# Gating of the row-gather ring: slot opening between the SP and Pool queues in `open_stream`, `stream_rows` and `gather`

A Trainium2 kernel in raw Bass, reviewed for correctness before it was run.

## The reference

~~~python
import numpy as np
import jax
import jax.numpy as jnp
def _softmax(x, axis=-1):
    return jax.nn.softmax(x, axis=axis)
def _gelu(x):
    return jax.nn.gelu(x, approximate=True)
def _silu(x):
    return jax.nn.silu(x)
def _sigmoid(x):
    return jax.nn.sigmoid(x)
def _layernorm(x, axis=-1, eps=1e-05):
    m = jnp.mean(x, axis=axis, keepdims=True)
    v = jnp.var(x, axis=axis, keepdims=True)
    return (x - m) / jnp.sqrt(v + eps)
def _scatter_add(tgt, idx, src, axis=0):
    return tgt.at[idx].add(src)
def _segment_sum(src, seg, n):
    return jax.ops.segment_sum(src, seg, n)
kernel_name = 'mk_gnn_preln_d2_gnn_r16_8c8140'
def setup_inputs(seed: int=0):
    np.random.seed(seed)
    _w = jnp.asarray
    def _rec_inputs():
        import jax
        import jax.numpy as jnp
        _gk = jax.random.key(seed)
        x = -0.0003713 + 1 * jax.random.normal(jax.random.fold_in(_gk, 1), (6250, 128), jnp.float32)
        src = jax.random.randint(jax.random.fold_in(_gk, 2), (200000,), 0, 6250, jnp.int32)
        dst = jnp.minimum((6250 * jax.random.uniform(jax.random.fold_in(_gk, 3), (200000,)) ** 2.0).astype(jnp.int32), 99999)
        _o = jnp.argsort(dst, stable=True)
        src = src[_o]
        dst = dst[_o]
        edge_attr_16 = 0.000312547 + 1.00004 * jax.random.normal(jax.random.fold_in(_gk, 12), (200000, 16), jnp.float32)
        return (x, src, dst, edge_attr_16)
    x, src, dst, edge_attr_16 = _rec_inputs()
    def _L0_gnn_setup():
        import jax, jax.numpy as jnp
        import numpy as np
        import math
        N = 6250
        E = 62500
        D = 128
        ED = 16
        L = 5
        MID = 3
        ALPHA = 0.2
        THETA = 0.2
        NEG_SLOPE_ATT = 0.2
        def _gat_layer(x, src, dst, ea, W, We, a_src, a_dst, a_edge, b, n):
            h = x @ W
            e = ea @ We
            s = (h @ a_src)[src] + (h @ a_dst)[dst] + e @ a_edge
            s = jax.nn.leaky_relu(s, NEG_SLOPE_ATT)
            smax = jax.ops.segment_max(s, dst, num_segments=n)
            ex = jnp.exp(s - jax.lax.stop_gradient(smax)[dst])
            denom = jax.ops.segment_sum(ex, dst, num_segments=n)
            alpha = ex / denom[dst]
            out = jax.ops.segment_sum(h[src] * alpha[:, None], dst, num_segments=n)
            return out + b
        def _forward(x, edge_index, edge_attr, Ws, Wes, a_srcs, a_dsts, a_edges, biases, mid_ws):
            n = x.shape[0]
            src0, dst0 = (edge_index[0], edge_index[1])
            deg = jax.ops.segment_sum(jnp.ones_like(dst0, dtype=x.dtype), dst0, num_segments=n)
            loop_attr = jax.ops.segment_sum(edge_attr, dst0, num_segments=n) / jnp.clip(deg, 1.0)[:, None]
            loops = jnp.arange(n, dtype=src0.dtype)
            src = jnp.concatenate([src0, loops])
            dst = jnp.concatenate([dst0, loops])
            ea = jnp.concatenate([edge_attr, loop_attr], axis=0)
            x0 = _gat_layer(x, src, dst, ea, Ws[0], Wes[0], a_srcs[0], a_dsts[0], a_edges[0], biases[0], n)
            h = x0
            for i in range(MID):
                c = _gat_layer(h, src, dst, ea, Ws[i + 1], Wes[i + 1], a_srcs[i + 1], a_dsts[i + 1], a_edges[i + 1], biases[i + 1], n)
                beta = math.log(THETA / (i + 1) + 1.0)
                h = (1.0 - ALPHA) * c + ALPHA * x0
                h = (1.0 - beta) * h + beta * (h @ mid_ws[i])
                h = jax.nn.leaky_relu(h, 0.01)
            return _gat_layer(h, src, dst, ea, Ws[L - 1], Wes[L - 1], a_srcs[L - 1], a_dsts[L - 1], a_edges[L - 1], biases[L - 1], n)
        key = jax.random.key(seed)
        ks = jax.random.split(key, 10)
        s = 1.0 / np.sqrt(D)
        se = 1.0 / np.sqrt(ED)
        return {'x': jax.random.normal(ks[0], (N, D), jnp.float32), 'edge_index': jax.random.randint(ks[1], (2, E), 0, N, dtype=jnp.int64), 'edge_attr': jax.random.normal(ks[2], (E, ED), jnp.float32), 'Ws': jax.random.normal(ks[3], (L, D, D), jnp.float32) * s, 'Wes': jax.random.normal(ks[4], (L, ED, D), jnp.float32) * se, 'a_srcs': jax.random.normal(ks[5], (L, D), jnp.float32) * s, 'a_dsts': jax.random.normal(ks[6], (L, D), jnp.float32) * s, 'a_edges': jax.random.normal(ks[7], (L, D), jnp.float32) * s, 'biases': jnp.zeros((L, D), jnp.float32), 'mid_ws': jax.random.normal(ks[8], (MID, D, D), jnp.float32) * s}
    _L0_gnn_all = _L0_gnn_setup()
    _L0_gnn_in = {k: v for k, v in _L0_gnn_all.items() if k in ('Ws', 'Wes', 'a_srcs', 'a_dsts', 'a_edges', 'biases', 'mid_ws')}
    del _L0_gnn_all
    def _L1_gnn_setup():
        import jax, jax.numpy as jnp
        import numpy as np
        N, E, C = (6250, 100000, 128)
        EPS = 1e-05
        def _bn(x, g, b):
            mu = jnp.mean(x, axis=0)
            var = jnp.mean((x - mu) ** 2, axis=0)
            return g * (x - mu) * jax.lax.rsqrt(var + EPS) + b
        key = jax.random.key(seed)
        ks = jax.random.split(key, 8)
        s = 1.0 / np.sqrt(C)
        return {'h': jax.random.normal(ks[0], (N, C), jnp.float32), 'src': jax.random.randint(ks[1], (E,), 0, N, jnp.int32), 'dst': jax.random.randint(ks[2], (E,), 0, N, jnp.int32), 'theta_w': jax.random.normal(ks[3], (C, C), jnp.float32) * s, 'phi_w': jax.random.normal(ks[4], (C, C), jnp.float32) * s, 'fc1_w': jax.random.normal(ks[5], (C, C), jnp.float32) * s, 'bn0_g': jnp.ones((C,), jnp.float32), 'bn0_b': jnp.zeros((C,), jnp.float32), 'bn1_g': jnp.ones((C,), jnp.float32), 'bn1_b': jnp.zeros((C,), jnp.float32)}
    _L1_gnn_all = _L1_gnn_setup()
    _L1_gnn_in = {k: v for k, v in _L1_gnn_all.items() if k in ('theta_w', 'phi_w', 'fc1_w', 'bn0_g', 'bn0_b', 'bn1_g', 'bn1_b')}
    del _L1_gnn_all
    return {'x': x, 'src': src, 'dst': dst, 'edge_attr_16': edge_attr_16, 'L0_gnn_Ws': _L0_gnn_in['Ws'], 'L0_gnn_Wes': _L0_gnn_in['Wes'], 'L0_gnn_a_srcs': _L0_gnn_in['a_srcs'], 'L0_gnn_a_dsts': _L0_gnn_in['a_dsts'], 'L0_gnn_a_edges': _L0_gnn_in['a_edges'], 'L0_gnn_biases': _L0_gnn_in['biases'], 'L0_gnn_mid_ws': _L0_gnn_in['mid_ws'], 'L1_gnn_theta_w': _L1_gnn_in['theta_w'], 'L1_gnn_phi_w': _L1_gnn_in['phi_w'], 'L1_gnn_fc1_w': _L1_gnn_in['fc1_w'], 'L1_gnn_bn0_g': _L1_gnn_in['bn0_g'], 'L1_gnn_bn0_b': _L1_gnn_in['bn0_b'], 'L1_gnn_bn1_g': _L1_gnn_in['bn1_g'], 'L1_gnn_bn1_b': _L1_gnn_in['bn1_b']}
def reference(x, src, dst, edge_attr_16, L0_gnn_Ws, L0_gnn_Wes, L0_gnn_a_srcs, L0_gnn_a_dsts, L0_gnn_a_edges, L0_gnn_biases, L0_gnn_mid_ws, L1_gnn_theta_w, L1_gnn_phi_w, L1_gnn_fc1_w, L1_gnn_bn0_g, L1_gnn_bn0_b, L1_gnn_bn1_g, L1_gnn_bn1_b):
    import jax
    import jax.numpy as jnp
    def _L0_gnn_ref(x, edge_index, edge_attr, Ws, Wes, a_srcs, a_dsts, a_edges, biases, mid_ws):
        import jax, jax.numpy as jnp
        import numpy as np
        import math
        N = 6250
        E = 62500
        D = 128
        ED = 16
        L = 5
        MID = 3
        ALPHA = 0.2
        THETA = 0.2
        NEG_SLOPE_ATT = 0.2
        def _gat_layer(x, src, dst, ea, W, We, a_src, a_dst, a_edge, b, n):
            h = x @ W
            e = ea @ We
            s = (h @ a_src)[src] + (h @ a_dst)[dst] + e @ a_edge
            s = jax.nn.leaky_relu(s, NEG_SLOPE_ATT)
            smax = jax.ops.segment_max(s, dst, num_segments=n)
            ex = jnp.exp(s - jax.lax.stop_gradient(smax)[dst])
            denom = jax.ops.segment_sum(ex, dst, num_segments=n)
            alpha = ex / denom[dst]
            out = jax.ops.segment_sum(h[src] * alpha[:, None], dst, num_segments=n)
            return out + b
        def _forward(x, edge_index, edge_attr, Ws, Wes, a_srcs, a_dsts, a_edges, biases, mid_ws):
            n = x.shape[0]
            src0, dst0 = (edge_index[0], edge_index[1])
            deg = jax.ops.segment_sum(jnp.ones_like(dst0, dtype=x.dtype), dst0, num_segments=n)
            loop_attr = jax.ops.segment_sum(edge_attr, dst0, num_segments=n) / jnp.clip(deg, 1.0)[:, None]
            loops = jnp.arange(n, dtype=src0.dtype)
            src = jnp.concatenate([src0, loops])
            dst = jnp.concatenate([dst0, loops])
            ea = jnp.concatenate([edge_attr, loop_attr], axis=0)
            x0 = _gat_layer(x, src, dst, ea, Ws[0], Wes[0], a_srcs[0], a_dsts[0], a_edges[0], biases[0], n)
            h = x0
            for i in range(MID):
                c = _gat_layer(h, src, dst, ea, Ws[i + 1], Wes[i + 1], a_srcs[i + 1], a_dsts[i + 1], a_edges[i + 1], biases[i + 1], n)
                beta = math.log(THETA / (i + 1) + 1.0)
                h = (1.0 - ALPHA) * c + ALPHA * x0
                h = (1.0 - beta) * h + beta * (h @ mid_ws[i])
                h = jax.nn.leaky_relu(h, 0.01)
            return _gat_layer(h, src, dst, ea, Ws[L - 1], Wes[L - 1], a_srcs[L - 1], a_dsts[L - 1], a_edges[L - 1], biases[L - 1], n)
        return _forward(x, edge_index, edge_attr, Ws, Wes, a_srcs, a_dsts, a_edges, biases, mid_ws)
    def _L1_gnn_ref(h, src, dst, theta_w, phi_w, fc1_w, bn0_g, bn0_b, bn1_g, bn1_b):
        import jax, jax.numpy as jnp
        import numpy as np
        N, E, C = (6250, 100000, 128)
        EPS = 1e-05
        def _bn(x, g, b):
            mu = jnp.mean(x, axis=0)
            var = jnp.mean((x - mu) ** 2, axis=0)
            return g * (x - mu) * jax.lax.rsqrt(var + EPS) + b
        n = h.shape[0]
        x_src = h[src]
        x_dst = h[dst]
        e = (x_dst - x_src) @ theta_w.T + x_src @ phi_w.T
        e = jax.nn.relu(_bn(e, bn0_g, bn0_b))
        e = e @ fc1_w.T
        e = jax.nn.relu(_bn(e, bn1_g, bn1_b))
        agg = jax.ops.segment_sum(e, dst, num_segments=n)
        cnt = jax.ops.segment_sum(jnp.ones((e.shape[0],), e.dtype), dst, num_segments=n)
        x = agg / jnp.maximum(cnt, 1.0)[:, None]
        return jax.nn.relu(x + h)
    edge_index = jnp.stack([src, dst])
    h = jnp.maximum(_layernorm(x, axis=-1), 0.0)
    x = x + _L0_gnn_ref(h, edge_index, edge_attr_16, L0_gnn_Ws, L0_gnn_Wes, L0_gnn_a_srcs, L0_gnn_a_dsts, L0_gnn_a_edges, L0_gnn_biases, L0_gnn_mid_ws)
    h = jnp.maximum(_layernorm(x, axis=-1), 0.0)
    x = x + _L1_gnn_ref(h, src, dst, L1_gnn_theta_w, L1_gnn_phi_w, L1_gnn_fc1_w, L1_gnn_bn0_g, L1_gnn_bn0_b, L1_gnn_bn1_g, L1_gnn_bn1_b)
    return x
_drawn_inputs = setup_inputs
def setup_inputs(seed=0):
    import zlib
    import numpy as np
    out = dict(_drawn_inputs(seed))
    spreads = {'L0_gnn_biases': (0.0, 0.1),
     'L1_gnn_bn0_g': (1.0, 0.2),
     'L1_gnn_bn0_b': (0.0, 0.601),
     'L1_gnn_bn1_g': (1.0, 0.2),
     'L1_gnn_bn1_b': (0.0, 0.281)}
    factors = {'edge_attr_16': 8.0,
     'L0_gnn_Wes': 8.0,
     'L0_gnn_a_srcs': 8.0,
     'L0_gnn_a_dsts': 8.0,
     'L0_gnn_a_edges': 8.0,
     'L0_gnn_mid_ws': 6.345}
    for name, (base, spread) in spreads.items():
        noise = np.random.default_rng([zlib.crc32(name.encode()), seed]).standard_normal(out[name].shape)
        drawn = base * np.exp(spread * noise) if base else spread * noise
        out[name] = jnp.asarray(drawn.astype(out[name].dtype))
    for name, factor in factors.items():
        out[name] = (out[name] * factor).astype(out[name].dtype)
    return out
~~~

## The kernel before

This version passed the check below.

Parts that the change does not touch are left out, as marked.

~~~python
import math
from contextlib import ExitStack
import numpy as np
import concourse.bass as bass
from concourse import mybir
ALU = mybir.AluOpType
ACT = mybir.ActivationFunctionType
AX = mybir.AxisListType
F32 = mybir.dt.float32
BF16 = mybir.dt.bfloat16
I32 = mybir.dt.int32
U32 = mybir.dt.uint32
P = 128
G = 4
GE = G * P
RING = 16
TURN = 2 * RING
UN = 8
AHEAD = 16
NO_NODE = 1 << 14
BIG = 2.0 ** 100
NO_MAX = 1e20
ATT_SLOPE, OUT_SLOPE = 0.2, 0.01
ALPHA, THETA = 0.2, 0.2
EPS = 1e-5
# ... lines 26 to 32 left out
def at(i):
    return slice(i, i + 1) if isinstance(i, int) else bass.ds(i, 1)
def span(start, size):
    return slice(start, start + size) if isinstance(start, int) else bass.ds(start, size)
def past(i, n):
    return i >= n if isinstance(i, int) else True
def software_pipeline(eng, n, unroll, stages, begin=None):
    low, high = min(o for o, _ in stages), max(o for o, _ in stages)
    first = -(-(unroll - low) // unroll)
# ... lines 42 to 90 left out
def gnn_kernel(nc, x, src, dst, edge_attr_16, Ws, Wes, a_srcs, a_dsts, a_edges, biases, mid_ws,
               theta_w, phi_w, fc1_w, bn0_g, bn0_b, bn1_g, bn1_b, out):
    N, C = x.shape
    E = src.shape[0]
    ED = edge_attr_16.shape[1]
    L = Ws.shape[0]
    assert C == P and L == 5
    NB = -(-N // P)
    TAIL = N - (NB - 1) * P
    BATCH = 8
    NQ = -(-E // GE)
    LAST = E - (NQ - 1) * GE
    NG = -(-(NQ + NB - 1) // UN) * UN
    NGP = 4
    NR = NGP * P
    PREP = NG - NB + 1
    ROWS = 456
    NBATCH = NG // UN
    TILES = UN * G
    LOOK, VALUES, TURNED, ADDED = 11, 9, 10, 2
    NTURN = -(-NQ // RING)
    USES = [len(range(k, NQ, RING)) for k in range(RING)]
    HALVES = [len(range(h, NTURN, 2)) for h in range(2)]
    QT = -(-NQ // NGP)
    EP = max(p for p in range(1, P + 1) if E % p == 0)
    ET = E // EP
    CH = 32
    CQ = 8
    NCH = NQ // CQ
    TC = P // ED
    HW = L + 1
# ... lines 122 to 124 left out
    TW = P + 3
    TABLE_PARTS = max(p for p in range(1, 9) if NB % p == 0)
    PB = NB // TABLE_PARTS
    LANE_BITS = 7
    QUAD_BITS = 9
    assert 1 << QUAD_BITS == GE and RING & (RING - 1) == 0
    betas = [math.log(THETA / (i + 1) + 1.0) for i in range(mid_ws.shape[0])]
    src_dram = nc.dram_tensor("sources_by_quad", [NTURN * RING * GE], I32, kind="Internal").ap()
    lane_dram = nc.dram_tensor("ends_by_lane", [E, 2], F32, kind="Internal").ap()
    lane_attr_dram = nc.dram_tensor("attributes_by_lane", [E, ED], F32, kind="Internal").ap()
    sorted_dram = nc.dram_tensor("ends_by_node", [E, 2], F32, kind="Internal").ap()
    sorted_attr_dram = nc.dram_tensor("attributes_by_node", [E, ED], F32, kind="Internal").ap()
    row_dram = nc.dram_tensor("group_table", [NR, 6], I32, kind="Internal").ap()
    done_dram = nc.dram_tensor("groups_done", [NR], I32, kind="Internal").ap()
    base_dram = nc.dram_tensor("group_bases", [NR], F32, kind="Internal").ap()
    fresh_dram = nc.dram_tensor("group_opens_quad", [NR], F32, kind="Internal").ap()
    order_dram = nc.dram_tensor("blocks_by_last_group", [NR], I32, kind="Internal").ap()
    tables = [nc.dram_tensor(f"node_table{i}", [NB * P, TW], F32, kind="Internal").ap() for i in range(2)]
    e0_dram = nc.dram_tensor("edge_features", [P, NQ * GE], F32, kind="Internal").ap()
# ... lines 144 to 146 left out
    with ctx:
        def sb(name, shape, dt=F32):
            return ctx.enter_context(nc.sbuf_tensor(name, shape, dt))
        def sem(name):
            return ctx.enter_context(nc.semaphore(name))
# ... lines 152 to 198 left out
        bank = [ctx.enter_context(nc.psum_tensor(f"bank{i}", [P, 512], F32)) for i in range(8)]
# ... lines 200 to 253 left out
        FLAGS_AT = NGP * GE
        PREV_AT = 2 * ET + 14 * P
# ... lines 256 to 383 left out
        rows_kept = sem("rows_kept")
        waited = {e: sem(f"waited_{e}") for e in ("dve", "pool", "sp", "act", "pe")}
        bn_act = sem("bn_act")
        bn_pe = sem("bn_pe")
# ... lines 388 to 403 left out
        out_stored = sem("out_stored")
        def stand_alone(eng, name):
            eng.sem_inc(waited[name], 1)
        IN_RANGE = "the tables' entries are counts of quads and blocks, clamped where they are made"
        def group_words(eng, r, low, high, waited_against=False):
            _, words = nc.values_load_multi_w_load_instructions(
                group_rows[0:1, at(r), low:high].rearrange("a g w -> a (g w)"), engines=(eng.engine,),
                min_val=0, max_val=NQ - 1, skip_runtime_bounds_check_because=None if waited_against else IN_RANGE)
            return [nc.s_assert_within(w, min_val=0, max_val=n - 1, skip_runtime_bounds_check_because=IN_RANGE)
                    for w, n in zip(words, (NB, NQ, RING, NB, NB, RING)[low:high])]
# ... lines 414 to 442 left out
        with nc.Block() as block:
# ... lines 444 to 453 left out
            @block.gpsimd
            def _(pool):
                c = Chain(pool, pool_chain)
                c.link(nc.gpsimd.memset(x0[:, NB - 1, :], 0.0))
# ... lines 458 to 557 left out
        LANDED = 16 * 3
# ... lines 559 to 579 left out
        CHUNKS, KEY_LOADS = ET // CH, 5
        SCATTERS = 32 * CH
        PASS_LINKS = 7 + 3 * P
# ... lines 583 to 607 left out
        def make_slots(dve, n):
            c = Chain(dve, slot_chain, n * PASS_LINKS)
            if n:
                dve.wait_ge(all_scattered, n)
                dve.wait_ge(loaded, 16 * (len(loads) + n * KEY_LOADS))
                c.link(nc.vector.tensor_single_scalar(tmp_i, tmp_i, LANE_BITS, op=ALU.arith_shift_right))
            else:
                c.link(nc.vector.tensor_single_scalar(tmp_i, dst_i, P - 1, op=ALU.bitwise_and))
            c.link(nc.vector.tensor_copy(keys_f, tmp_i))
            with dve.Fori(0, P) as b:
                Chain(dve, slot_count, b + n * P).link(
                    nc.vector.tensor_scalar(out=hit_f, in0=keys_f, scalar1=lane_row[0:EP, at(b)], scalar2=None,
                                            op0=ALU.is_equal, op1=ALU.add, accum_out=bin_count[0:EP, at(b)]))
                stand_alone(dve, "dve")
            dve.wait_ge(slot_counted, n + 1)
            c.link(nc.vector.tensor_copy(bin_total, bank[6][:, P:2 * P]))
# ... lines 624 to 627 left out
            with dve.Fori(0, P) as b:
# ... lines 629 to 631 left out
                c.link(nc.vector.tensor_tensor_scan(run_f, hit_i, hit_i, bin_starts[0:EP, at(b)], ALU.add, ALU.bypass))
                stand_alone(dve, "dve")
                c.link(nc.vector.copy_predicated(slot_f, hit_i, run_f))
                stand_alone(dve, "dve")
            def place(i, k, turn):
                if past(i, 2):
                    dve.wait_ge(scattered[k], SCATTERS * (turn + n * (CHUNKS // 2)))
                    stand_alone(dve, "dve")
                nc.vector.tensor_copy(slot_ring[:, k, :], slot_f[:, span(i * CH, CH)]).then_inc(chunk_made, 1)
            software_pipeline(dve, CHUNKS, 2, [(0, place)])
        def count_slots(pe, n):
            pe.wait_ge(slot_count, (n + 1) * P)
            nc.tensor.matmul(bank[6][:, 0:P], before[0:EP, :], bin_count[0:EP, :], start=True, stop=True)
            nc.tensor.matmul(bank[6][:, P:2 * P], ones[0:EP, :], bin_count[0:EP, :], start=True, stop=True)\
                .then_inc(slot_counted, 1)
        def scatter_all(pool, n):
            _, _, _, ends_to, attributes_to = by_pass[n]
            def scatter(i, k, turn):
                pool.wait_ge(chunk_made, i + (n * CHUNKS + 1))
                pool.wait_ge(chunk_landed[k], LANDED * (turn + (n * (CHUNKS // 2) + 1)))
                stand_alone(pool, "pool")
                for t in range(CH):
                    nc.gpsimd.indirect_dma_start(
                        ends_to, bass.IndirectOffsetOnAxis(ap=slot_ring[:, k, t:t + 1], axis=0),
                        chunk[:, k, t, :], None).then_inc(scattered[k], 16)
                    nc.gpsimd.indirect_dma_start(
                        attributes_to, bass.IndirectOffsetOnAxis(ap=slot_ring[:, k, t:t + 1], axis=0),
                        chunk_attr[:, k, t, :], None).then_inc(scattered[k], 16)
            software_pipeline(pool, CHUNKS, 2, [(0, scatter)])
            for k in range(2):
                pool.wait_ge(scattered[k], SCATTERS * (CHUNKS // 2) * (n + 1))
            pool.sem_inc(all_scattered, 1)
        with nc.Block() as block:
            @block.sync
            def _(sp):
                unordered = sp.value_load(flag[0:1, 0:1], min_val=0, max_val=1)
                with sp.If(unordered == 0):
                    load_quad_dst(sp, dst, False)
# ... lines 670 to 677 left out
            def _(dve):
                unordered = dve.value_load(flag[0:1, 0:1], min_val=0, max_val=1)
                with dve.If(unordered == 1):
                    for n in range(2):
                        make_slots(dve, n)
            @block.tensor
            def _(pe):
                unordered = pe.value_load(flag[0:1, 0:1], min_val=0, max_val=1)
                with pe.If(unordered == 1):
                    for n in range(2):
                        count_slots(pe, n)
            @block.gpsimd
            def _(pool):
                unordered = pool.value_load(flag[0:1, 0:1], min_val=0, max_val=1)
                with pool.If(unordered == 1):
                    for n in range(2):
                        scatter_all(pool, n)
        hp, hp_t, part, own = (node_ring[:, i, :, :] for i in range(4))
        def prepare_rows(block, call, sources, turned, weights, evacuate, table):
# ... lines 697 to 699 left out
            def _(sp):
                to, of = table
                for part_no in range(TABLE_PARTS):
                    blocks = slice(part_no * PB, (part_no + 1) * PB)
                    sp.wait_ge(rows_copied, n0 + (part_no + 1) * PB)
                    stand_alone(sp, "sp")
                    sp.dma_start(to[:, blocks, :], of[:, blocks, :]).then_inc(table_stored, 16)
                sp.wait_ge(table_stored, 16 * TABLE_PARTS * (call + 1))
                stand_alone(sp, "sp")
            @block.vector
            def _(dve):
                software_pipeline(dve, NB, 2, sources(dve))
            @block.tensor
            def _(pe):
# ... lines 714 to 718 left out
                def project(i, k, turn):
# ... lines 720 to 722 left out
                    nc.tensor.matmul(bank[4 + k][:, 0:width], hp_t[:, k, :], weights, start=True, stop=True)\
                        .then_inc(rows_made, 1)
                software_pipeline(pe, NB, 2, [(0, turn_rows), (-1, project)])
            @block.scalar
            def _(act):
# ... lines 728 to 732 left out
                def copy_rows(i, k, turn):
                    act.wait_ge(rows_made, n0 + i + 1)
                    evacuate(i, bank[4 + k][:, 0:width]).then_inc(rows_copied, 1)
                software_pipeline(act, NB, 2, [(0, copy_turned), (-1, copy_rows)])
        LN_LINKS = 8
        def normalise(block, call, rows_in):
# ... lines 739 to 747 left out
                c.link(nc.vector.tensor_add(ln_mv[:, :, 0], mean_e, mean_o))
                c.link(nc.vector.tensor_sub(half_gap, mean_e, mean_o))
                c.link(nc.vector.tensor_scalar(out=ln_mv[:, :, 0], in0=ln_mv[:, :, 0], scalar1=0.5, scalar2=None,
                                               op0=ALU.mult))
                c.link(nc.vector.tensor_mul(half_gap, half_gap, half_gap))
                c.link(nc.vector.tensor_add(sq_e, sq_e, sq_o))
                c.link(nc.vector.scalar_tensor_tensor(out=sq_e, in0=half_gap, scalar=C / 4.0, in1=sq_e,
                                                      op0=ALU.mult, op1=ALU.add))
                dve.wait_ge(ln_act, call + 1)
                c.link(nc.vector.reciprocal(ln_mv[:, :, 1], ln_stat[:, :, 3]))
                c.link(nc.vector.tensor_mul(ln_mv[:, :, 1], ln_mv[:, :, 1], real_rows[:, :]))
            @block.scalar
            def _(act):
                act.wait_ge(ln_chain, call * LN_LINKS + 6)
                nc.scalar.activation(ln_stat[:, :, 3], ln_stat[:, :, 2], ACT.Sqrt, bias=eps_col[:, :], scale=1.0 / C)\
                    .then_inc(ln_act, 1)
        def block_of(t, b):
            return t[:, at(b), :].rearrange("p a c -> p (a c)")
        def rows_of(t, b):
            return t[:, at(b), 1:P + 1].rearrange("p a c -> p (a c)")
        def norm_rows(call):
            def sources(dve):
                def make(i, k, turn):
                    if past(i, 2):
                        dve.wait_ge(src_transposed, call * NB + i - 1)
                    nc.vector.tensor_scalar(out=hp[:, k, :], in0=block_of(x0, i), scalar1=ln_mv[:, at(i), 0],
                                            scalar2=ln_mv[:, at(i), 1], op0=ALU.subtract, op1=ALU.mult)\
                        .then_inc(src_made, 1)
                return [(0, make)]
            return sources
        def relu_turned(to, of):
            return nc.scalar.activation(to, of, ACT.Relu)
        def biased_turned(to, of):
            return nc.scalar.activation(to, of, ACT.Identity, bias=bias_cols[:, 0:1])
        def to_hx(i, product):
            return nc.scalar.activation(hx[:, at(i), 1:TW].rearrange("p a c -> p (a c)"), product, ACT.Copy)
        def to_acc(i, product):
            return nc.scalar.activation(acc[:, at(i), 1:TW].rearrange("p a c -> p (a c)"), product, ACT.Copy)
        hx_table = (tab_blocks[0], hx)
        acc_table = (tab_blocks[1][:, :, 1:TW], acc[:, :, 1:TW])
        def load_first_turns(sp):
            for half in range(2):
                sp.dma_start(idx[:, half, :, :], idx_turns[half], allow_slow_non_contiguous=True).then_inc(idx_landed[half], 16)
        def open_stream(sp):
            load_first_turns(sp)
            sp.sem_inc(slots_open, RING)
        def stream_rows(block, layer):
            q0 = layer * NQ
            @block.sync
            def _(sp):
                def load_idx(i, k, turn):
                    if k % RING == 0 and past(i, TURN):
                        half = k // RING
                        sp.dma_start(idx[:, half, :, :], idx_turns[at(turn * 2 + half)].rearrange("t p s q -> (t p) s q"),
                                     allow_slow_non_contiguous=True)\
                            .then_inc(idx_landed[half], 16)
                def relay(i, k, turn):
                    s = k % RING
                    sp.wait_ge(rows_landed[s], 16 * G * (layer * USES[s] + turn * 2 + (k // RING + 1)))
                    sp.sem_inc(quads_ready, 1)
                def open_slot(i, k, turn):
                    if past(i, RING):
                        groups = sp.value_load(done_of[0:1, at(i - RING)], min_val=1, max_val=NG)
                        sp.wait_ge(slot_free, groups + layer * NG)
                        sp.sem_inc(slots_open, 1)
                software_pipeline(sp, NQ, TURN, [(12, load_idx), (0, relay), (3, open_slot)])
                if 1 <= layer < L:
                    load_first_turns(sp)
                    sp.wait_ge(slot_free, (layer + 1) * NG)
                    sp.sem_inc(slots_open, RING)
                if layer == L - 1:
                    sp.dma_start(fresh_of, fresh_dram.rearrange("(a g) -> a g", a=1)[:, 0:NG].broadcast_to([P, NG]))\
                        .then_inc(fresh_landed, 16)
                    for part_no in range(TABLE_PARTS):
                        blocks_of = slice(part_no * PB, (part_no + 1) * PB)
                        sp.wait_ge(v_scaled, part_no + 1)
                        sp.dma_start(tab_blocks[L % 2][:, blocks_of, 1:P + 1], acc[:, blocks_of, 1:P + 1])\
                            .then_inc(table_stored, 16)
            @block.gpsimd
            def _(pool):
                if layer == L:
                    pool.wait_ge(table_stored, 16 * TABLE_PARTS * 3)
                elif layer > 1:
                    pool.wait_ge(rows_stored, 16 * NB * (layer - 1))
                def gather(i, k, turn):
                    half, s = k // RING, k % RING
                    if s == 0:
                        pool.wait_ge(idx_landed[half], 16 * (layer * HALVES[half] + turn + 1))
                    pool.wait_ge(slots_open, q0 + i + 1)
                    stand_alone(pool, "pool")
                    for q in range(G):
                        nc.gpsimd.indirect_dma_start(
                            rows[:, s, q * TW:(q + 1) * TW], None, tables[layer % 2],
                            bass.IndirectOffsetOnAxis(ap=idx[:, half, s, q:q + 1].bitcast(U32), axis=0))\
                            .then_inc(rows_landed[s], 16)
                software_pipeline(pool, NQ, TURN, [(0, gather)])
        def words_of(slot, word):
            return rows[:, at(slot), :].rearrange("p a (q w) -> p (a q) w", w=TW)[:, :, word]
        def quad_dst(quad):
            return dst_of[:, at(quad), :].rearrange("p a (q b) -> p (a q) b", b=1).broadcast_to([P, G, P])
        def base_of(i):
            return group_base[:, at(i)]
        lanes_by_tile = lane_row[:, :].rearrange("p (a c) -> p a c", a=1).broadcast_to([P, G, P])
        START_LINKS = 9
        TILE_LINKS, CARRY_LINKS, SHIFT_LINKS = 4, 8, 11
        SCAN_LINKS = TILE_LINKS + CARRY_LINKS + SHIFT_LINKS
        WEIGHTS_AT = TILE_LINKS + CARRY_LINKS + 6
        NORM_LINKS = 3
        def attend(block, layer):
            g0 = layer * NG
            q0 = layer * NQ
            b0 = layer * NBATCH
            first, last = layer == 0, layer == L - 1
            state = hx if first else acc
            room = first_scratch if first else scratch
            n0, m0 = (layer + 1) * NB, (layer - 1) * NB
            start0 = layer * START_LINKS
            PIECES = 8 if first else 3
            stream_rows(block, layer)
            def again(i, n):
                return not first or past(i, n)
            def groups(*stages):
                return [(offset, stage, 0, NG) for offset, stage in stages]
            def blocks(*stages):
                return [(offset, stage, PREP, PREP + NB) for offset, stage in stages]
            def place_of(k):
                return (k // UN) % 2, (k % UN) * G
            turned_bank = [bank[r][:, 0:GE // 2].bitcast(BF16) for r in range(2)]
            turned_logit, turned_keep = bank[2][0:TILES, P:2 * P], bank[2][0:TILES, 2 * P:3 * P]
            spread_ends = bank[2][0:TILES, 3 * P:3 * P + 4 * TILES]
            turned_top = bank[2][:, 0:TILES]
            values = [bank[r][:, 0:TILES * 6] for r in (3, 7)]
            tail, head, inner, begins = (room.ends[:, i, :] for i in range(4))
            carry, back = room.carried[:, 0, :], room.carried[:, 1, :]
            @block.vector
            def _(dve):
                c = Chain(dve, start_chain, start0)
                logit, pair, rest = small[:, 2, :], small[:, 3:5, :], small[:, 5:7, :]
                if first:
# ... lines 887 to 890 left out
                    c.link(nc.vector.memset(acc[:, :, :], 0.0))
                else:
                    dve.wait_ge(rows_copied, n0)
                    c.link(nc.vector.tensor_add(logit, acc[:, :, P + 1], acc[:, :, P + 2]))
# ... lines 895 to 899 left out
                if not first:
# ... lines 901 to 903 left out
                    nc.vector.memset(acc[:, :, 0], 1.0)
                else:
                    dve.sem_inc(start_chain, 2)
                    c.n += 2
                pieces = room.block_values.rearrange("p b (a w) -> p w a b", w=3)
# ... lines 909 to 911 left out
                c.link(nc.vector.tensor_sub(pieces[:, 2], rest, pieces[:, 1]))
                stand_alone(dve, "dve")
                now = {}
                def fetch(s):
                    if isinstance(s, int) and s + LOOK >= ROWS:
                        return
                    now["quad"], now["slot"], now["late_block"] = group_words(dve, s + LOOK, 1, 4, waited_against=True)
                    if last and isinstance(s, int) and s == PREP:
                        dve.wait_ge(x_landed, 64)
                        bias_blocks = bias_last[:, :].rearrange("p (a c) -> p a c", a=1).broadcast_to([P, NB, P])
                        nc.vector.tensor_add(x0[:, :, :], x0[:, :, :], bias_blocks).then_inc(last_bias, 1)
                        dve.wait_ge(last_bias, 1)
                def make_mask(i, k, b):
                    if again(i, AHEAD):
                        dve.wait_ge(slot_free, g0 + i - (AHEAD - 1))
                    nc.vector.scalar_tensor_tensor(out=mask[:, k, :].rearrange("p (q c) -> p q c", c=P),
                                                   in0=lanes_by_tile, scalar=base_of(i), in1=quad_dst(now["quad"]),
                                                   op0=ALU.add, op1=ALU.is_equal).then_inc(edges_made, 1)
                def add_terms(i, k, b):
                    quad, slot = now["quad"], now["slot"]
                    r, t = place_of(k)
                    dve.wait_ge(quads_ready, quad + (q0 + 1))
                    of_edges = terms[:, at(quad), :, layer:HW:L - layer].rearrange("p a q w -> p (a q) w")
                    nc.vector.tensor_add(room.edge[:, r, t:t + G, :],
                                         rows[:, at(slot), :].rearrange("p a (q w) -> p (a q) w", w=TW)[:, :, P + 1:P + 3],
                                         of_edges).then_inc(edges_made, 1)
                def top_by_tile(i, k, b):
# ... lines 939 to 942 left out
                    c.link(nc.vector.tensor_copy(room.keep[:, 0:P], turned_keep))
                    nc.vector.tensor_reduce(room.inner, room.keep[:, 1:P], AX.X, ALU.min)
                    c.link(nc.vector.tensor_tensor_scan(room.ahead, room.keep[:, 0:P], turned_logit, -BIG,
                                                        ALU.min, ALU.max))
                    c.link(nc.vector.tensor_tensor_scan(room.back, room.keep[:, P:0:-1], room.ahead[:, ::-1], -BIG,
                                                        ALU.min, ALU.max))
                    c.link(nc.vector.tensor_copy(carry[:, 0:1], carry[:, TILES:TILES + 1]))
                def top_by_batch(i, k, b):
# ... lines 951 to 954 left out
                    c.link(nc.vector.tensor_copy(room.ends.rearrange("p a t -> p (a t)"), spread_ends))
                    nc.vector.tensor_tensor(out=room.through, in0=inner, in1=begins, op=ALU.min)
                    c.link(nc.vector.tensor_tensor(out=room.through_back[:, 0:TILES - 1], in0=inner[:, 0:TILES - 1],
                                                   in1=begins[:, 1:TILES], op=ALU.min))
                    nc.vector.tensor_tensor_scan(carry[:, 1:TILES + 1], room.through, tail, carry[:, 0:1],
                                                 ALU.min, ALU.max)
                    c.link(nc.vector.tensor_tensor_scan(room.back_row, room.through_back[:, ::-1], head[:, ::-1], -BIG,
                                                        ALU.min, ALU.max))
                    c.link(nc.vector.tensor_tensor(out=back[:, 0:TILES - 1], in0=room.back_row[:, TILES - 2::-1],
                                                   in1=begins[:, 1:TILES], op=ALU.min))
                    own_tile = ident[0:TILES, 0:TILES].rearrange("p (a t) -> p a t", a=1).broadcast_to([TILES, 2, TILES])
                    c.link(nc.vector.tensor_mul(room.own, room.carried[:, :, 0:TILES], own_tile))
                    c.link(nc.vector.reduce_sum(room.into, room.own, AX.X))
                    c.link(nc.vector.tensor_tensor_scan(room.ahead, room.keep[:, 0:P], turned_logit, room.into[:, 0:1],
                                                        ALU.min, ALU.max))
                    c.link(nc.vector.tensor_tensor_scan(room.tile_top[:, ::-1], room.keep[:, P:0:-1],
                                                        room.ahead[:, ::-1], room.into[:, 1:2], ALU.min, ALU.max))
                def shift_edges(i, k, b):
                    if k % UN:
# ... lines 974 to 978 left out
                    edge_logit, top_logit = room.logit[:, 0, :], room.logit[:, 1, :]
                    n = 2 if first else 1
                    dve.wait_ge(values_spread, g0 + i + UN)
                    dve.wait_ge(tops_turned, b0 + b + 1)
# ... lines 983 to 986 left out
                    c.link(nc.vector.scalar_tensor_tensor(out=room.begun, in0=carry[0:1, 0:1], scalar=edge[0:1, 0, 1:2],
                                                          in1=dst_value[0:1, 0:1], op0=ALU.min, op1=ALU.add))
                    nc.vector.memset(edge[0:1, 0, 1:2], -BIG)
                    nc.vector.scalar_tensor_tensor(out=room.logit, in0=room.logit, scalar=ATT_SLOPE, in1=room.logit,
# ... lines 991 to 1002 left out
                    c.link(nc.vector.scalar_tensor_tensor(out=room.change[:, 0, :], in0=edge[:, :, 1], scalar=0.0,
                                                          in1=room.fall, op0=ALU.min, op1=ALU.max))
                    pieces = room.parts[:, r, :, :].rearrange("p t w -> p w t")
                    piece = [pieces[:, w:w + 3 * n - 2:3] for w in range(3)]
# ... lines 1007 to 1011 left out
                def add_change(i, k, b):
                    changed = bank[4 + (k + 1) % 2][:, 3 * P:]
                    if again(i, 1):
                        dve.wait_ge(slot_free, g0 + i)
                    dve.wait_ge(change_summed, g0 + i + 1)
                    if first:
# ... lines 1018 to 1023 left out
                def accumulate(i, k, b):
                    late = now["late_block"]
                    dve.wait_ge(rescale_made, g0 + i + 1)
                    dve.wait_ge(slot_free, g0 + i + 1)
                    dve.wait_ge(change_summed, g0 + (min(i + 2, NG) if isinstance(i, int) else i + 2))
                    if again(i, 1):
                        dve.wait_ge(acc_added, (2 if first else 1) * i if first else NG * (layer + 1) + i)
                    of_block = acc[:, at(late), 0:P + 1].rearrange("p a c -> p (a c)")
                    if first:
# ... lines 1033 to 1045 left out
                def invert_weight(i, k, b):
                    now["whole_block"] = order_word(dve, i - PREP)
                    dve.wait_ge(acc_added, NG * (layer + 1) + i)
                    stand_alone(dve, "dve")
                    nc.vector.reciprocal(share[:, k % 2, :], acc[:, at(now["whole_block"]), 0]).then_inc(share_made, 1)
# ... lines 1051 to 1117 left out
            def _(pe):
# ... lines 1119 to 1170 left out
                def sum_change(i, k, b):
# ... lines 1172 to 1176 left out
                    elif not first:
                        pe.wait_ge(acc_added, NG * (layer + 1) + i - 2)
                    if again(i, 2):
                        pe.wait_ge(change_added, g0 + i - 1)
# ... lines 1181 to 1184 left out
                def weigh(i, k, b):
# ... lines 1186 to 1192 left out
                    elif not first:
                        pe.wait_ge(acc_added, NG * (layer + 1) + i - 1)
                    if again(i, 1):
                        pe.wait_ge(change_added, g0 + i)
# ... lines 1197 to 1201 left out
                    for q in range(G):
                        ins = nc.tensor.matmul(bank[4 + r][:, 0:P + 1], room.weighted[:, r, q * P:(q + 1) * P],
                                               rows[:, at(slot), q * TW:q * TW + P + 1].rearrange("p a w -> p (a w)"),
                                               start=(q == 0), stop=(q == G - 1))
                    ins.then_inc(slot_free, 1)
                turned_at, mixed_at, product_at = bank[6][:, 0:P], bank[6][:, P:2 * P], bank[6][:, 2 * P:4 * P]
                def turn_rows(i, k, b):
# ... lines 1209 to 1221 left out
                def project(i, k, b):
                    j = i - PREP
                    pe.wait_ge(src_copied, n0 + (min(j + 2, NB) if isinstance(i, int) else j + 2))
                    pe.wait_ge(rows_copied, n0 + j)
                    if last:
# ... lines 1227 to 1243 left out
            def _(act):
# ... lines 1245 to 1250 left out
                def weigh_mask(i, k, b):
# ... lines 1252 to 1254 left out
                    if again(i, 2):
                        act.wait_ge(slot_free, g0 + i - 1)
                    for q in range(G):
                        ins = nc.scalar.activation(room.weighted[:, k % 2, q * P:(q + 1) * P], mask[:, k, q * P:(q + 1) * P],
# ... lines 1259 to 1270 left out
                def hot_lanes(i, k, b):
                    if past(i, 2):
                        act.wait_ge(slot_free, g0 + i - 1)
                    nc.scalar.activation(hot[:, k % 2, :], mask[:, k, :], ACT.Copy).then_inc(lanes_hot, 1)
                def copy_turned(i, k, b):
# ... lines 1276 to 1361 left out
        FIRST_LOADS, COUNT_AT, CHUNK_LOADS = 8, 32, 40
        START_BANKS = (4, 5, 7, 0)
        N_CHUNKS = NCH + 1
# ... lines 1365 to 1370 left out
        with nc.Block() as block:
# ... lines 1372 to 1380 left out
            def _(sp):
# ... lines 1382 to 1391 left out
                sp.dma_start(group_rows[:, :, :], row_dram[0:ROWS, :].rearrange("(a g) w -> a g w", a=1))\
                    .then_inc(tables_loaded, 16)
                sp.dma_start(done_of[:, :], done_dram[0:NQ].rearrange("(a g) -> a g", a=1)).then_inc(tables_loaded, 16)
                sp.dma_start(group_base[:, :], base_dram.rearrange("(a g) -> a g", a=1)[:, 0:NG].broadcast_to([P, NG]))\
                    .then_inc(tables_loaded, 16)
# ... lines 1397 to 1403 left out
            @block.gpsimd
            def _(pool):
                pool.wait_ge(table_stored, 16 * TABLE_PARTS)
            @block.tensor
            def _(pe):
# ... lines 1409 to 1425 left out
                def turn_attributes(i, k, turn):
                    r = k % 2
                    pe.wait_ge(attr_landed[k], 16 * (turn + 1) + (32 if i == NCH else 0) if isinstance(i, int)
                               else 16 * (turn + 1))
                    if past(i, 2):
# ... lines 1431 to 1569 left out
        MERGE_LINKS = 9
# ... lines 1571 to 1597 left out
        def scale_sums(block, layer):
            @block.gpsimd
            def _(pool):
                def scale(i, k, turn):
                    if past(i, 2):
                        pool.wait_ge(own_made, layer * NB + i - 1)
                        stand_alone(pool, "pool")
                    nc.gpsimd.tensor_mul(part[:, k, :], rows_of(acc, i), from_acc[:, at(i)].broadcast_to([P, P]))\
# ... lines 1606 to 1646 left out
        with nc.Block() as block:
# ... lines 1648 to 1651 left out
            def _(act):
# ... lines 1653 to 1660 left out
                def place_rows(i, k, turn):
                    act.wait_ge(quads_ready, now["quad"] + (q0 + 1))
                    if past(i, 4):
                        act.wait_ge(feat_summed, i - 3)
# ... lines 1665 to 1667 left out
                    nc.scalar.activation(rows_st[:, k % 4, :].rearrange("p (q c) -> p q c", q=G),
                                         rows[:, at(now["slot"]), :].rearrange("p a (q w) -> p (a q) w", w=TW)[:, :, 1:P + 1],
                                         ACT.Identity, scale=fresh_of[:, at(i)]).then_inc(slot_free, 1)
                def place_u(i, k, turn):
                    if past(i, 2):
# ... lines 1673 to 1676 left out
                def store(i, k, turn):
# ... lines 1678 to 1681 left out
                    stand_alone(act, "act")
                    act.dma_start(e0_dram[:, span(quad * GE, GE)], feat[:, k % 4, :]).then_inc(feat_stored, 16)
                software_pipeline(act, NG, UN, [(2, place_rows), (0, place_u), (-2, store)], fetch)
                act.wait_ge(feat_stored, 16 * NG)
            @block.tensor
            def _(pe):
                def spread_lanes(i, k, turn):
                    r = k % 2
                    pe.wait_ge(slot_free, g0 + i + 1)
                    if past(i, 2):
                        pe.wait_ge(hot_made, i - 1)
# ... lines 1693 to 1748 left out
        FILL = NQ * GE / E
# ... lines 1750 to 1780 left out
        with nc.Block() as block:
            @block.sync
            def _(sp):
                def load(i, k, turn):
                    if past(i, 8):
                        sp.wait_ge(relu_made, i - 7)
                    sp.dma_start(feat_in[:, k, :], e0_dram[:, span(i * GE, GE)]).then_inc(feat_landed[k], 16)
                software_pipeline(sp, NQ, BATCH, [(0, load)])
            @block.scalar
# ... lines 1790 to 1817 left out
        EMPTY = (NQ * GE - E) / E
# ... lines 1819 to 1858 left out
        with nc.Block() as block:
            @block.gpsimd
            def _(pool):
                software_pipeline(pool, NG, BATCH, [(0, hots(nc.gpsimd, pool, "pool", range(2, G), c_hot_late))])
            @block.sync
            def _(sp):
                def load(i, k, turn):
                    quad = group_word(sp, i, 1, NQ)
                    if past(i, 8):
                        sp.wait_ge(c_relu, i - 7)
                    sp.dma_start(feat_in[:, k, :], e0_dram[:, span(quad * GE, GE)]).then_inc(feat_landed[k], 16)
                software_pipeline(sp, NG, BATCH, [(0, load)])
            @block.scalar
# ... lines 1872 to 1965 left out
_INS = ['x', 'src', 'dst', 'edge_attr_16', 'L0_gnn_Ws', 'L0_gnn_Wes', 'L0_gnn_a_srcs', 'L0_gnn_a_dsts',
        'L0_gnn_a_edges', 'L0_gnn_biases', 'L0_gnn_mid_ws', 'L1_gnn_theta_w', 'L1_gnn_phi_w', 'L1_gnn_fc1_w',
        'L1_gnn_bn0_g', 'L1_gnn_bn0_b', 'L1_gnn_bn1_g', 'L1_gnn_bn1_b']
def kernel(**inputs):
# ... lines 1970 to 1973 left out
    for name in _INS:
        a = np.ascontiguousarray(inputs[name])
        arrays[f"in_{name}"] = a
        args.append(nc.dram_tensor(f"in_{name}", a.shape, mybir.dt.from_np(a.dtype), kind="ExternalInput").ap())
    shape = tuple(inputs['x'].shape)
    out = nc.dram_tensor("out", shape, F32, kind="ExternalOutput").ap()
# ... lines 1980 to 1983 left out
~~~

## The change

The gathers fill a ring of 16 row slots, and a slot may be refilled once the last group that reads its old quad is done. Previously SP loaded that group count from `done_of`, waited on `slot_free` and passed the permission on through `slots_open`, one count per quad. Now Pool loads four counts at a time and waits on `slot_free` itself, which takes a semaphore hop and SP's in-order queue out of the refill path. `slots_open` remains as a once-per-layer signal that the ring is ready.

~~~diff
--- before.py
+++ after.py
@@ -789,9 +789,9 @@
             for half in range(2):
                 sp.dma_start(idx[:, half, :, :], idx_turns[half], allow_slow_non_contiguous=True).then_inc(idx_landed[half], 16)
         def open_stream(sp):
             load_first_turns(sp)
-            sp.sem_inc(slots_open, RING)
+            sp.sem_inc(slots_open, 1)
         def stream_rows(block, layer):
             q0 = layer * NQ
             @block.sync
             def _(sp):
@@ -804,18 +804,13 @@
                 def relay(i, k, turn):
                     s = k % RING
                     sp.wait_ge(rows_landed[s], 16 * G * (layer * USES[s] + turn * 2 + (k // RING + 1)))
                     sp.sem_inc(quads_ready, 1)
-                def open_slot(i, k, turn):
-                    if past(i, RING):
-                        groups = sp.value_load(done_of[0:1, at(i - RING)], min_val=1, max_val=NG)
-                        sp.wait_ge(slot_free, groups + layer * NG)
-                        sp.sem_inc(slots_open, 1)
-                software_pipeline(sp, NQ, TURN, [(12, load_idx), (0, relay), (3, open_slot)])
+                software_pipeline(sp, NQ, TURN, [(12, load_idx), (0, relay)])
                 if 1 <= layer < L:
                     load_first_turns(sp)
                     sp.wait_ge(slot_free, (layer + 1) * NG)
-                    sp.sem_inc(slots_open, RING)
+                    sp.sem_inc(slots_open, 1)
                 if layer == L - 1:
                     sp.dma_start(fresh_of, fresh_dram.rearrange("(a g) -> a g", a=1)[:, 0:NG].broadcast_to([P, NG]))\
                         .then_inc(fresh_landed, 16)
                     for part_no in range(TABLE_PARTS):
@@ -828,14 +823,23 @@
                 if layer == L:
                     pool.wait_ge(table_stored, 16 * TABLE_PARTS * 3)
                 elif layer > 1:
                     pool.wait_ge(rows_stored, 16 * NB * (layer - 1))
+                now = {}
                 def gather(i, k, turn):
                     half, s = k // RING, k % RING
                     if s == 0:
                         pool.wait_ge(idx_landed[half], 16 * (layer * HALVES[half] + turn + 1))
-                    pool.wait_ge(slots_open, q0 + i + 1)
-                    stand_alone(pool, "pool")
+                    if isinstance(i, int) and i == 0:
+                        pool.wait_ge(slots_open, layer + 1)
+                        stand_alone(pool, "pool")
+                    if past(i, RING):
+                        if k % G == 0:
+                            _, now["done"] = nc.values_load_multi_w_load_instructions(
+                                done_of[0:1, span(i - RING, min(G, NQ - i) if isinstance(i, int) else G)],
+                                engines=(pool.engine,), min_val=1, max_val=NG)
+                        pool.wait_ge(slot_free, now["done"][k % G] + layer * NG)
+                        stand_alone(pool, "pool")
                     for q in range(G):
                         nc.gpsimd.indirect_dma_start(
                             rows[:, s, q * TW:(q + 1) * TW], None, tables[layer % 2],
                             bass.IndirectOffsetOnAxis(ap=idx[:, half, s, q:q + 1].bitcast(U32), axis=0))\
~~~

## The check

The check is the build for the chip, then a run in the instruction-level simulator with its race detector on. The run must end, and the outputs must be finite and agree with the reference within bounds. The ways it can end:

A. it passes
B. a data race: two accesses to the same memory (SBUF, PSUM or DRAM) that nothing orders, a PSUM bank conflict among them
C. a semaphore race: a wait that different increments can meet, or an increment or clear that is not ordered with a wait and can change what the wait sees
D. deadlock or hang: instructions wait on each other for ever, whether the build finds the cycle, the simulator stops, or the run times out
E. NaN or inf turns up in an output or on the way
F. wrong values: finite, but they differ from the reference by more than the check allows
G. a read of memory that was never written or still holds another tile's data, or an access out of bounds
H. the build refuses the kernel: no space, an operand or instruction that the hardware rules do not allow, or a check of the builder such as low-precision accumulation
I. the chip stops the program with an error

## The review, before the run

**Ring slots (`rows[:, s]`).** The gathers write them. DVE (`add_terms`) and PE (`weigh`) read them in layers 0 to 4, and ACT (`place_rows`) reads them in layer 5. The new order is `pool.wait_ge(slot_free, now["done"][k % G] + layer * NG)`, with the same semaphore and value SP used.

- Quad i-16's last `weigh` follows DVE's `add_terms`. That waited on `quads_ready`, which SP raises only after `rows_landed[s]` reached its full count.
- So the old readers, the old DMA write and SP's wait on `rows_landed[s]` all precede the new gather. Losing the SP hop loses none of these edges.

**Which count is used.** NQ = ceil(200000/512) = 391.

- `software_pipeline` at unroll 32 and offset 0 peels i = 0..31, loops over 32..383 and peels 384..390.
- Loads occur at k % 4 == 0 and cover `done_of[i-16 .. i-13]`. Entry `k % G` is therefore `done_of[i-16]` for each quad.
- The first load is at i = 16, k = 16. The loop body and the tail both begin at k = 0, so no stale `now["done"]` is used.
- The last load, at i = 388, takes min(4, 3) = 3 words, used by k = 4, 5, 6. The highest index is 374, and `done_dram[0:NQ]` filled 391 entries. No read is out of range or unwritten.

**`slots_open` counts.** Each layer now gets one increment.

- The end of layers 1..4 (`if 1 <= layer < L`) opens layers 2..5. `open_stream` must open layers 0 and 1.
- The old scheme needed RING + (NQ - RING) = NQ per layer, so it also needed one opening per layer. Pool's `layer + 1` matches that.
- Increments for layers 2..5 follow `slot_free >= (layer + 1) * NG`, so quads 0..15 of the next layer find every slot free. Quads 1..15 need no wait of their own, because Pool is in order behind quad 0.
- An omitted direct increment by RING would break this. Both visible ones were changed.

**Index buffer.** `load_idx` for i runs at step i-12, after SP relayed quad i-13. It overwrites indices of quads i-32..i-17, whose rows have landed. Pool still waits on `idx_landed` at s == 0. Turns are 25, split 13 and 12, unchanged.

**Semaphore races.** `slot_free` has PE as its only incrementer in layers 0..4 and ACT in layer 5, and SP's `L * NG` wait separates the two. Values reach 6 × 440 = 2640. The next increment of `rows_landed[s]` follows SP's wait for the previous use, as above.

**Deadlock.** Old `open_slot(i)` sat behind `relay(i-3)`, so the new condition is weaker. `LOOK` is 11 groups and consecutive groups advance at most one quad, so the pipeline needs about 11 quads beyond the one being finished, fewer than 16. SP's remaining stages never wait for Pool to pass quad i before supplying its index turn.

**Build.** `values_load_multi_w_load_instructions` with `engines=(eng.engine,)` and a dynamic [1, n] view is already used by `group_words`. Register-valued waits on Pool already exist in `scatter_all`. The final loop trip reaches i = 380 for a load, so its span ends at 368. Four words are live at once, which is modest.

**DMA waits.** The stand-alone increment still follows the wait before each gated gather. An `idx_landed` wait may now be carried by the register load, but that load precedes the gathers in the same queue.

**Least trusted place: Pool's first read of `done_of`, at i = 16 of layer 0.** SP's DMA fills it with `then_inc(tables_loaded, 16)`. Pool has no wait on `tables_loaded`, and the load comes before the `slot_free` wait.

- Pool's edges are `slots_open >= 1`, the `idx_landed` waits, `wait_ge(table_stored, 16 * TABLE_PARTS)` and any block boundary.
- SP, DVE, PE and Pool load `flag` at the top of an earlier block with no wait, which implies a barrier at block ends.
- SP read `done_of` in the old code, so SP must wait for the load before the stream. If that wait precedes `open_stream` or the block end, Pool is covered.
- The omitted lines after the table loads leave some doubt.

Numerics and layouts are untouched.

A 0.81, B 0.07, C 0.03, D 0.04, E 0.005, F 0.01, G 0.01, H 0.02, I 0.005.

Forecast: A

## The result

The version read memory that it had not written, or went out of bounds.

~~~text
RuntimeError: Attempt to read data for sbuf tensor done_of (id: 36) accessed memory that's uninitialized
~~~

## The repair

A later version passed the same check. Against the failing version:

~~~diff
--- before.py
+++ after.py
@@ -826,18 +826,20 @@
                     pool.wait_ge(rows_stored, 16 * NB * (layer - 1))
                 now = {}
                 def gather(i, k, turn):
                     half, s = k // RING, k % RING
                     if s == 0:
                         pool.wait_ge(idx_landed[half], 16 * (layer * HALVES[half] + turn + 1))
                     if isinstance(i, int) and i == 0:
                         pool.wait_ge(slots_open, layer + 1)
                         stand_alone(pool, "pool")
+                    if layer == 0 and isinstance(i, int) and i == RING:
+                        pool.wait_ge(tables_loaded, 48)
                     if past(i, RING):
                         if k % G == 0:
                             _, now["done"] = nc.values_load_multi_w_load_instructions(
                                 done_of[0:1, span(i - RING, min(G, NQ - i) if isinstance(i, int) else G)],
                                 engines=(pool.engine,), min_val=1, max_val=NG)
                         pool.wait_ge(slot_free, now["done"][k % G] + layer * NG)
                         stand_alone(pool, "pool")
                     for q in range(G):
                         nc.gpsimd.indirect_dma_start(
~~~

## Why

**The fault.** `done_of` is an SBUF table filled by one SP DMA: `sp.dma_start(done_of[:, :], done_dram[0:NQ].rearrange("(a g) -> a g", a=1)).then_inc(tables_loaded, 16)`. Before the change its reader in the refill path was SP itself, through `groups = sp.value_load(done_of[0:1, at(i - RING)], min_val=1, max_val=NG)`. The change deletes that read and puts one on Pool: `_, now["done"] = nc.values_load_multi_w_load_instructions(`. The data dependency moved to another engine, but no wait on `tables_loaded` moved with it.

**Order of events in layer 0.**

- Pool passes its `table_stored` wait, the `idx_landed` wait and `pool.wait_ge(slots_open, layer + 1)`. In `open_stream`, the one `slots_open` increment follows only the issue of the index-turn loads, and nothing shown ties it to `done_of`; where `open_stream` is called is left out.
- Quads 0 to 15 have no further slot wait. Pool issues 16 × 4 = 64 gathers and need not wait for any to land.
- At i = 16, `past(i, RING)` is first true and k % 4 is 0. Pool loads `done_of[0..3]` ahead of its `slot_free` wait. No shown wait on Pool covers the load of the table.

The old read was later. `open_slot` had offset 3 beside `relay` at offset 0, so SP came to quad 16 about three steps ahead of relaying it. By then SP had been held by `rows_landed` for about a dozen quads. The new read is behind the issue of the first 64 gathers, not behind their landing.

The simulator reached the Pool load before the DMA had written the table, so it found bytes never written: `Attempt to read data for sbuf tensor done_of (id: 36) accessed memory that's uninitialized`. The missing edge could also have appeared as a data race. Here the read came before the bytes it read were first written, which makes it case G.

**The repair.** `if layer == 0 and isinstance(i, int) and i == RING:` with `pool.wait_ge(tables_loaded, 48)` puts the edge back on the engine that now reads. Three loads are shown on that semaphore, of `group_rows`, `done_of` and `group_base`, at 16 each. The value 48 is therefore the full count of all three, and it cannot be met with part of `done_of` outstanding if those are the only ones.

The wait sits directly before Pool's first load. Later quads and layers follow it in the same queue, and no later reload of the table is shown, so once is enough. It is a cure: it orders the read behind the write. Both added lines matter, and nothing else in the failing version was altered. The `slots_open` counts, the `done_of` index arithmetic and the `slot_free` wait stay as they were, and the check passed.

**Not settled.** The message names neither the engine nor the trip; i = 16 in layer 0 is counted from the code. The lines that ordered SP's old read are left out. Whether more increments reach `tables_loaded` in those lines is not shown either; the passing run speaks for 48 being enough.

## On a chip

Yes, depending on timing: the Trainium skill's "DMA: Bandwidth & Descriptors" says data has landed only when the full semaphore increment has arrived, and nothing shown made Pool wait for that. If the load came first, Pool would take old SBUF bytes as the group count; by the code, too small a count can let a row slot be overwritten while still in use, and too large a count can hang the `slot_free` wait. No chip run is shown, and what the builder's runtime bounds check would do with such a word is not shown.

## The review in hindsight

The review named the right place, "Pool's first read of `done_of`, at i = 16 of layer 0", and noted that Pool has no wait on `tables_loaded`. It still forecast A with 0.81, and gave G only 0.01.

The step that went wrong is the reliance on "SP must wait for the load before the stream. If that wait precedes `open_stream` or the block end, Pool is covered." That condition was never established. A wait on SP protects SP. It protects Pool only if a later signal or barrier carries it over, and in layer 0 `slots_open` follows nothing but `load_first_turns` inside `open_stream`; where that is called is left out. The barrier inferred from the `flag` loads would carry such a wait only if SP made it before the barrier; engines meeting at a barrier does not by itself show that a DMA has landed.

A second slip is "`done_dram[0:NQ]` filled 391 entries. No read is out of range or unwritten." It checked which entries the load covers, which does not show that they were written in time; that question came up only under the least trusted place.

The diff showed the missing wait without the omitted lines, though those could still have held an ordering: a read moved from SP to Pool, and no completion wait was added on Pool. With a table whose load may not have begun to land, an uninitialised read was at least as likely a symptom as a race, yet of the little doubt that was left more went to B than to G.

## What to carry to other kernels

When a change moves a read from one engine to another, list every wait the old reader had passed and find each one again in the new reader's queue, or in a signal raised after it that the new reader waits on. The engine that reads a DMA-filled table is covered if it waits for the completion semaphore's full count, or for a signal raised after such a wait; another engine's wait does not serve by itself. Check the first trip separately, since an early ungated stretch can bring the new reader to the table long before the old one would have reached it. Showing that a load covers every index says nothing about whether it has landed.
